# A change to a kernel

A Trainium2 kernel in raw Bass. Each change is traced through the code before it is run; then its result is given, and at the end why.

## The inputs

The reference program's inputs, by name, type and shape:

~~~text
x: float32 [1, 1024, 128]
ctx_1024: float32 [1, 6404, 128]
mask_BxSxS2_bk1: bool [1, 1024, 6404]
L0_xattn_Wq: float32 [128, 128]
L0_xattn_bq: float32 [128]
L0_xattn_Wk: float32 [128, 128]
L0_xattn_bk: float32 [128]
L0_xattn_Wv: float32 [128, 128]
L0_xattn_bv: float32 [128]
L0_xattn_Wo: float32 [128, 128]
L0_xattn_bo: float32 [128]
L0_ffn_gate_w: float32 [8, 128]
L0_ffn_w1: float32 [512, 8, 128]
L0_ffn_b1: float32 [8, 512]
L0_ffn_w2: float32 [128, 8, 512]
L0_ffn_b2: float32 [8, 128]
~~~

## The kernel

This version passes the check below. Parts that the changes do not touch are left out, as marked.

~~~python
import concourse.bass as bass
from concourse import mybir
from contextlib import ExitStack
F32 = mybir.dt.float32
BF16 = mybir.dt.bfloat16
U8 = mybir.dt.uint8
U16 = mybir.dt.uint16
I32 = mybir.dt.int32
ACT = mybir.ActivationFunctionType
ALU = mybir.AluOpType
AX = mybir.AxisListType
P = 128
S, D, H = 1024, 128, 16
HD = D // H
S2 = 6404
E, F = 8, 512
QT = S // P
FT = F // P
T = -(-S2 // P)
PAD = T * P - S2
KW = T * P
SCALE = float(HD) ** -0.5
BIG = 2.0 ** 100
# ... lines 24 to 29 stand in the diff
        def sb(name, shape, dt):
            return es.enter_context(nc.sbuf_tensor(name, shape, dt))
        def sem(name):
            return es.enter_context(nc.semaphore(name))
        kparts_dram = nc.dram_tensor("kparts_dram", (3, P, P), BF16, kind="Internal").ap()
        qparts_dram = nc.dram_tensor("qparts_dram", (3, P, S), BF16, kind="Internal").ap()
        mask_u8 = sb("mask_u8", [P, QT, KW], U8)
        ctx_sb = sb("ctx_sb", [P, T, D], F32)
        x_sb = sb("x_sb", [P, QT, D], F32)
        arenaA = sb("arenaA", [P, 4096], F32)
        arenaB = sb("arenaB", [P, 4, 1024], F32)
        qS = sb("qS", [P, H, S], BF16)
        arenaC = sb("arenaC", [P, 1664], F32)
        wT = sb("wT", [P, 4, D], F32)
# ... lines 44 to 46 left out
        w1T = sb("w1T", [P, E, FT, P], F32)
        w2T = sb("w2T", [P, E, FT, D], F32)
        brow = sb("brow", [1, 4, D], F32)
        ones = sb("ones", [P, 512], F32)
        ident = sb("ident", [P, P], F32)
        identb = sb("identb", [P, P], BF16)
        nbig = sb("nbig", [P, P], BF16)
        maskT = sb("maskT", [P, 2, S], BF16)
        stat = sb("stat", [P, 6, QT], F32)
        cbuf = sb("cbuf", [P, D], F32)
        cT = sb("cT", [P, P], F32)
        kres = sb("kres", [P, 2, P], F32)
        kparts = sb("kparts", [P, 3, P], BF16)
        knext = sb("knext", [P, H, P], BF16)
# ... lines 61 to 66 stand in the diff
        hot = sb("hot", [64, 64], F32)
        plan = sb("plan", [1, 72], I32)
        s2row = sb("s2row", [1, P], F32)
# ... lines 70 to 76 left out
        tmax = peak[:, 0:128].rearrange("p (h t) -> p h t", t=QT)
        rmax = peak[:, 768:896].rearrange("p (h t) -> p h t", t=QT)
        mres = peak[:, 128:384].rearrange("p (a k) -> p a k", a=2)
        mparts = peak[:, 384:576].bitcast(BF16).rearrange("p (c k) -> p c k", c=3)
        mpT = peak[:, 576:768].bitcast(BF16).rearrange("p (c k) -> p c k", c=3)
        xn = arenaA[:, 0:1024].rearrange("p (t d) -> p t d", d=D)
# ... lines 83 to 88 stand in the diff
        gate_raw = early[0:E, 1536:1664]
        b1_raw = early[0:E, 1664:2176]
# ... lines 91 to 97 stand in the diff
        x2 = after[:, 0:1024].rearrange("p (t d) -> p t d", d=D)
        xn2 = after[:, 1024:2048].rearrange("p (t d) -> p t d", d=D)
        x2T = after[:, 2048:3072]
        ctxq = after[:, 3072:4096].rearrange("p (t d) -> p t d", d=D)
        ctxqT = after[:, 4096:5120]
# ... lines 103 to 108 stand in the diff
        bank = es.enter_context(nc.psum_tensor("bank", [P, 8, 512], F32))
        maskT_ps = bank[:, 7, :].bitcast(BF16)
        b6 = bank[:, 6, :]
        names = ("x_in w_in row_in gate_in b1_in b2_in w1_in w2_in ctx_in ctxpad mask_in pad const ln "
                 "sqrt xnT_ps xT_sb q_ps q_sb qw qr qzero wt_ps wt_sb wtb_ps wtb_sb "
                 "and_ cs cs_ps cs_sb pl_ps pl_sb plan_ready act_ev pe_w acc0 "
# ... lines 115 to 122 stand in the diff
        def _(sp):
            sp.dma_start(x_sb[:, :, :], x.rearrange("a (p t) d -> p (a t) d", t=QT)).then_inc(s["x_in"], 16)
            for i, w in enumerate((Wq, Wk, Wv, Wo)):
# ... lines 126 to 131 stand in the diff
            sp.wait_ge(s["q_sb"], 4)
            sp.dma_start(qparts_dram.rearrange("c p q -> p c q"), qparts[:, :, :]).then_inc(s["qw"], 16)
            sp.wait_ge(s["qw"], 16)
            sp.wait_ge(s["qzero"], 1)
            for c in range(NC):
                sp.dma_start(qS[c * HD:(c + 1) * HD, :, :],
                             qparts_dram[c // 3, :, :].rearrange("(h d) q -> d h q", d=HD)).then_inc(s["qr"], 16)
            def key_rows(i, chain, written, read, copied):
                sp.wait_ge(chain, i * 4 + 4)
                sp.dma_start(kparts_dram.rearrange("c p k -> p c k"), kparts[:, :, :]).then_inc(written, 16)
                sp.wait_ge(written, i * 16 + 16)
                sp.sem_inc(s["sp_at"], 1)
                sp.wait_ge(copied, i + 1)
                for c in range(NC):
                    sp.dma_start(knext[c * HD:(c + 1) * HD, :, :],
                                 kparts_dram[c % 3, :, :].rearrange("(h d) k -> d h k", d=HD)).then_inc(read, 16)
# ... lines 148 to 171 stand in the diff
            nc.gpsimd.memset(ident[:, :], 0.0).then_inc(s["const"], 1)
            pool.wait_ge(s["const"], 1)
            nc.gpsimd.affine_select(out=ident[:, :], in_=ident[:, :], compare_op=ALU.not_equal, fill=1.0,
                                    base=0, pattern=[[-1, P]], channel_multiplier=1).then_inc(s["const"], 1)
            nc.gpsimd.memset(ones[:, :], 1.0).then_inc(s["const"], 1)
            nc.gpsimd.memset(s2row[:, :], float(S2)).then_inc(s["const"], 1)
            pool.wait_ge(s["const"], 4)
            nc.gpsimd.tensor_copy(identb[:, :], ident[:, :]).then_inc(s["const"], 1)
            nc.gpsimd.memset(nbig[:, :], 0.0).then_inc(s["const"], 1)
            nc.gpsimd.memset(tri[:, :], 1.0).then_inc(s["const"], 1)
            pool.wait_ge(s["const"], 7)
            nc.gpsimd.affine_select(out=nbig[:, :], in_=nbig[:, :], compare_op=ALU.not_equal, fill=-BIG,
                                    base=0, pattern=[[-1, P]], channel_multiplier=1).then_inc(s["const"], 1)
            nc.gpsimd.affine_select(out=tri[:, :], in_=tri[:, :], compare_op=ALU.is_gt, fill=0.0,
                                    base=0, pattern=[[1, 64]], channel_multiplier=-1).then_inc(s["const"], 1)
            nc.gpsimd.iota(iota_s[:, :], [[1, 64]], base=0, channel_multiplier=0,
                           allow_small_or_imprecise_dtypes=True).then_inc(s["const"], 1)
            nc.gpsimd.iota(iota_p[:, :], [[0, 1]], base=0, channel_multiplier=1,
                           allow_small_or_imprecise_dtypes=True).then_inc(s["const"], 1)
            nc.gpsimd.iota(iota_e[:, :], [[0, QT], [1, E]], base=0, channel_multiplier=0,
                           allow_small_or_imprecise_dtypes=True).then_inc(s["const"], 1)
            nc.gpsimd.memset(mask_u8[:, :, 0:PAD], 1).then_inc(s["pad"], 1)
            nc.gpsimd.memset(ctx_sb[:, 0, :], 0.0).then_inc(s["ctxpad"], 1)
            pool.wait_ge(s["ctxpad"], 1)
            pool.dma_start(ctx_sb[PAD:P, 0, :], ctx_in[0, 0:P - PAD, :]).then_inc(s["ctx_in"], 16)
            nc.gpsimd.memset(qS[64:P, :, :].bitcast(F32), 0.0).then_inc(s["qzero"], 1)
# ... lines 198 to 213 stand in the diff
                pool.wait_ge(ct, i + 1)
# ... lines 215 to 226 stand in the diff
            c = [0]
            def step(ins):
                c[0] += 1
                ins.then_inc(done, 1)
                dve.wait_ge(done, c[0])
            mean, var, root, inv, t1 = (stat[:, k, :] for k in range(5))
            step(nc.vector.tensor_reduce(mean, xin, axis=AX.X, op=ALU.add))
# ... lines 234 to 245 left out
        def parts3(dve, dst, src, res, chain, base):
            nc.vector.tensor_copy(dst[0], src).then_inc(chain, 1)
            dve.wait_ge(chain, base + 1)
            nc.vector.tensor_tensor(res[0], src, dst[0], ALU.subtract).then_inc(chain, 1)
            dve.wait_ge(chain, base + 2)
            nc.vector.tensor_copy(dst[1], res[0]).then_inc(chain, 1)
            dve.wait_ge(chain, base + 3)
            nc.vector.tensor_tensor(dst[2], res[0], dst[1], ALU.subtract).then_inc(chain, 1)
        @block.vector
        def _(dve):
            dve.wait_ge(s["x_in"], 16)
            layer_norm(dve, x_sb[:, :, :], xn, sq, s["ln"], s["sqrt"])
            for k in range(2):
                dve.wait_ge(s["xnT_ps"], k + 1)
                nc.vector.tensor_copy(xT[:, 512 * k:512 * k + 512], bank[:, k, :]).then_inc(s["xT_sb"], 1)
# ... lines 261 to 276 stand in the diff
                dve.wait_ge(s["and_"], c)
                nc.vector.tensor_tensor(av[:, :, 0:w], av[:, :, 0:w], av[:, :, w:2 * w], ALU.bitwise_and).then_inc(s["and_"], 1)
                c += 1
            dve.wait_ge(s["and_"], c)
            ab = and_acc[:, :].bitcast(U8).rearrange("p (t b) -> p t b", b=P)[:, :, 0:4]
            nc.vector.tensor_reduce(cnt4[:, :], ab, axis=AX.X, op=ALU.add).then_inc(s["pl_sb"], 1)
            dve.wait_ge(s["pl_ps"], 1)
            nc.vector.tensor_scalar(tcol[0:T, 0:1], b6[0:T, 0:1], 4.0 * P - 0.5, None, ALU.is_lt).then_inc(s["pl_sb"], 1)
            dve.wait_ge(s["pl_ps"], 2)
            nc.vector.tensor_copy(tcol[0:T, 1:2], b6[0:T, 1:2]).then_inc(s["pl_sb"], 1)
            dve.wait_ge(s["pl_sb"], 3)
# ... lines 288 to 295 stand in the diff
            dve.wait_ge(s["cs_ps"], 2)
            nc.vector.tensor_copy(vsrow[:, :], b6[0:1, 256:384]).then_inc(s["cs_sb"], 1)
# ... lines 298 to 341 stand in the diff
                key_parts(i, s["ct"], s["ctsb"], s["kv"], s["kch"])
            def key_copy(i):
                dve.wait_ge(s["kr"], i * 144 + 144)
                nc.vector.tensor_copy(kcur[:, :, :], knext[:, :, :]).then_inc(s["kc"], 1)
# ... lines 346 to 348 left out
            def value_copy():
                nc.vector.tensor_copy(vcur[:, :, 0:HD], b6[:, 2 * P:3 * P].rearrange("p (h d) -> p h d", d=HD)).then_inc(s["vc"], 1)
            def add(i, k):
                dve.wait_ge(s["pv"], i * 8 + k + 3)
                dve.wait_ge(s["ac"], i * 8 + k + 2)
# ... lines 354 to 360 stand in the diff
            value_copy()
            mask_copy(0)
            with dve.Fori(0, n) as i:
                for k in range(8):
                    if k >= 1:
                        add(i, k - 1)
# ... lines 367 to 370 left out
                    if k == 6:
                        dve.wait_ge(s["qk"], i * 16 + 16)
                        key_copy(i + 1)
                add(i, 7)
                value_copy()
            dve.wait_ge(s["ac"], n * 8 + 2)
            nc.vector.memset(stat[:, 5, :], 0.0).then_inc(s["fin_x"], 1)
            for hf in range(2):
# ... lines 379 to 385 stand in the diff
                if hf:
                    dve.wait_ge(s["u_dve"], 5)
                nc.vector.tensor_scalar(flag, U[:, :, HD], 0.0, None, ALU.is_equal).then_inc(s["u_dve"], 1)
                dve.wait_ge(s["u_dve"], c0 + 1)
                nc.vector.scalar_tensor_tensor(weight, flag, float(S2), U[:, :, HD], ALU.mult, ALU.add).then_inc(s["u_dve"], 1)
# ... lines 391 to 393 left out
                last.then_inc(s["u_dve"], 1)
                dve.wait_ge(s["u_dve"], c0 + 3)
                nc.vector.tensor_tensor(cq, tmp, U[:, :, 0:HD], ALU.add)
                nc.vector.reciprocal(inv, weight).then_inc(s["u_dve"], 1)
                dve.wait_ge(s["u_dve"], c0 + 4)
                nc.vector.tensor_tensor(cq, cq, over(inv), ALU.mult).then_inc(s["u_dve"], 1)
# ... lines 400 to 438 left out
            for k in range(2):
                dve.wait_ge(s["gT_ps"], k + 1)
                nc.vector.tensor_copy(epi_e[:, 512 * k:512 * k + 512], bank[0:E, k, :]).then_inc(s["gT_sb"], 1)
            dve.wait_ge(s["b2ps"], 1)
            nc.vector.tensor_tensor(x2, x2, bank[:, 2:4, :].rearrange("p a (t d) -> p (a t) d", d=D), ALU.add).then_inc(s["yacc"], 1)
            for e in range(E):
                for t in range(QT):
                    dve.wait_ge(s["yps"], e * QT + t + 1)
                    dve.wait_ge(s["yacc"], max(1, (e - 1) * QT + t + 2))
                    last = nc.vector.scalar_tensor_tensor(x2[:, t, :], bank[:, 6 + t % 2, 0:P], ge[9][:, t, e:e + 1], x2[:, t, :],
                                                          ALU.mult, ALU.add).then_inc(s["yacc"], 1)
        @block.scalar
        def _(act):
            act.wait_ge(s["ln"], 6)
            nc.scalar.activation(stat[:, 2, :], stat[:, 1, :], ACT.Sqrt).then_inc(s["sqrt"], 1)
            act.wait_ge(s["wt_ps"], 1)
            nc.scalar.activation(wT[:, :, :], bank[:, 4, :].rearrange("p (a b) -> p a b", a=4), ACT.Copy).then_inc(s["wt_sb"], 1)
# ... lines 456 to 465 stand in the diff
            with act.Fori(0, n) as i:
                for u in range(16):
                    act.wait_ge(s["qk"], i * 16 + u + 1)
# ... lines 469 to 476 stand in the diff
                for k in range(2 * FT):
                    c = e * 2 * FT + k
                    act.wait_ge(s["hps"], c + 1)
                    if e >= 2 and k == 0:
                        act.wait_ge(s["yps"], (e - 1) * QT)
                    nc.scalar.activation(hT[:, e % 2, k // 2, 512 * (k % 2):512 * (k % 2) + 512], bank[:, 4 + c % 2, :],
                                         ACT.Gelu_apprx_tanh, bias=b1T[:, k // 2, e:e + 1]).then_inc(s["hact"], 1)
        @block.tensor
        def _(pe):
            mm = nc.tensor.matmul
            pe.wait_ge(s["const"], 12)
# ... lines 488 to 498 left out
            for k in range(2):
                pe.wait_ge(s["xT_sb"], k + 1)
                mm(bank[:, 2 + k, :], wT[:, 0, :], xT[:, 512 * k:512 * k + 512], start=True, stop=False)
                last = mm(bank[:, 2 + k, :], brow[0:1, 0, :], ones[0:1, :], start=False, stop=True)
            last.then_inc(s["q_ps"], 1)
            pe.wait_ge(s["gate_in"], 16)
            pe.wait_ge(s["b1_in"], 16)
            last = nc.tensor.transpose(bank[:, 5, 0:E], gate_raw[:, :], ident[0:E, 0:E])
            for a in range(FT):
# ... lines 508 to 523 stand in the diff
            mm(b6[0:T, 1:2], tri[0:T, 0:T], tcol[0:T, 0:1], start=True, stop=True).then_inc(s["pl_ps"], 1)
# ... lines 525 to 530 stand in the diff
            mm(b6[0:1, 256:384], csT[:, :], wT[:, 2, :], start=True, stop=True).then_inc(s["cs_ps"], 1)
            pe.wait_ge(s["cs_sb"], 3)
            mm(b6[:, 384:512], ones[0:1, 0:P], vsrow[0:1, :], start=True, stop=False)
            mm(b6[:, 384:512], s2row[0:1, :], brow[0:1, 2, :], start=False, stop=True).then_inc(s["cs_ps"], 1)
            pe.wait_ge(s["cs_sb"], 4)
            pe.wait_ge(s["plan_ready"], 1)
            pe.wait_ge(s["pl_sb"], 5)
            n = pe.value_load(plan[0:1, 64:65], min_val=1, max_val=T)
            def project(i, cb, ct, ctsb, kv, values):
                pe.wait_ge(cb, i + 1)
                nc.tensor.transpose(b6[:, 0:P], cbuf[:, :], ident[:, :]).then_inc(ct, 1)
                pe.wait_ge(ctsb, i + 1)
                mm(b6[:, P:2 * P], wT[:, 1, :], cT[:, :], start=True, stop=False)
                last = mm(b6[:, P:2 * P], brow[0:1, 1, :], ones[0:1, 0:P], start=False, stop=True)
                if values:
                    mm(b6[:, 2 * P:3 * P], cT[:, :], wT[:, 2, :], start=True, stop=False)
# ... lines 547 to 578 stand in the diff
            def scores(i, u, ui, tile_of):
                pe.wait_ge(s["ex"], i * 16 + ui + 1)
                kk = u // 2
                for a in range(2):
# ... lines 583 to 585 left out
                    last = mm(o, kcur[:, h, :], qS[:, h, cols], start=False, stop=True)
                last.then_inc(s["qk"], 1)
            def mask_turn(i):
                pe.wait_ge(s["mb"], i + 1)
                for t in range(QT):
                    last = nc.tensor.transpose(maskT_ps[:, t * P:(t + 1) * P], mbf[:, t, :], identb[:, :])
# ... lines 592 to 598 stand in the diff
            scores(0, 1, 1, 0)
            with pe.Fori(0, n) as i:
                for k in range(8):
# ... lines 602 to 607 left out
                    pe.wait_ge(s["ac"], i * 8 + k + 1)
                    if k == 0:
                        pe.wait_ge(s["vc"], i + 1)
                    for j in range(4):
                        last = mm(bank[32 * j:32 * j + 32, 4 + k % 2, :], vcur[:, 4 * (k // 2) + j, :],
                                  arenaB[:, (2 * k + j // 2) % 4, 512 * (j % 2):512 * (j % 2) + 512], start=True, stop=True,
                                  tile_position=(0, 32 * j))
                    last.then_inc(s["pv"], 1)
                    if k == 1:
# ... lines 617 to 622 stand in the diff
                for t in range(4):
                    for gg in range(4):
                        q = (4 * hf + t) * P
                        last = nc.tensor.transpose(bank[:, 4 * hf + t, gg * P:(gg + 1) * P], accU[:, gg, q:q + P], ident[:, :])
                last.then_inc(s["u_ps"], 1)
            for t in range(QT):
                pe.wait_ge(s["u_dve"], 5 * (t // 4) + 5)
# ... lines 630 to 641 stand in the diff
                if t % 4 == 3:
                    last.then_inc(s["x2T_ps"], 1)
            pe.wait_ge(s["x2T_sb"], 2)
            for t in range(QT):
                last = mm(bank[:, 2, t * E:(t + 1) * E], x2T[:, t * P:(t + 1) * P], gateT[:, :], start=True, stop=True)
            last.then_inc(s["lg"], 1)
            def up(e):
                for k in range(2 * FT):
                    c = e * 2 * FT + k
                    if c >= 2:
                        pe.wait_ge(s["hact"], c - 1)
                    mm(bank[:, 4 + c % 2, :], w1T[:, e, k // 2, :], x2T[:, 512 * (k % 2):512 * (k % 2) + 512],
                       start=True, stop=True).then_inc(s["hps"], 1)
# ... lines 655 to 696 left out
~~~

## The check

Each version is built for the chip and then run in the instruction-level simulator with its race detector on. The run must end, and the outputs must be finite and agree with the reference within bounds. A version can fail by a data race, a semaphore race, a deadlock, NaN or inf, wrong values, a read of memory that it has not written, or a refusal by the build. The simulator fills memory that was never written with NaN and refuses most reads of bytes that still belong to an earlier tile. The race detector takes semaphore waits and drains, with what follows from them, as order. Queue order serves between TensorE's matmuls and transposes, except in the row-tile case below; on another engine it does not order a compute instruction's write after an earlier compute instruction's read, whatever the distance. It also counts as data races, when nothing orders them, two engines on one PSUM bank and 32-partition quadrant, reads included; two matmuls from different row tiles of one tiling mode into one bank and quadrant; and two Pool instructions in which different Q7 cores both read or both write the same 16 partitions, the cores being counted from each operand's start partition. A wait on an engine's compute instruction covers its earlier compute instructions. Most reads of SBUF or PSUM bytes last written under another tensor's name are refused, padding included.

## Change 1, to the kernel above

~~~diff
--- before.py
+++ after.py
@@ -24,6 +24,9 @@
 EPS = 1e-5
 GATE_STEPS = 18
 NC = 9
+CHUNKS = -(-T // 4)
+BOUND = 40.0
+CTX_CUTS = [(1, 12), (12, 24), (24, 36), (36, T)]
 SHIFT_ROW = 96
 def build(nc, x, ctx_in, mask, Wq, bq, Wk, bk, Wv, bv, Wo, bo, gate_w, w1, b1, w2, b2, out):
     with ExitStack() as es:
@@ -61,6 +64,9 @@
         vcur = sb("vcur", [P, H, 32], F32)
         cnt4 = sb("cnt4", [P, T], F32)
         tcol = sb("tcol", [64, 4], F32)
+        headsel = sb("headsel", [P, H], F32)
+        norms = sb("norms", [H, 24], F32)
+        bound = sb("bound", [1, 4], F32)
         tri = sb("tri", [64, 64], F32)
         iota_s = sb("iota_s", [64, 64], F32)
         iota_p = sb("iota_p", [64, 1], F32)
@@ -83,6 +89,7 @@
         sq = arenaA[:, 1024:2048].rearrange("p (t d) -> p t d", d=D)
         qres = [arenaA[:, 1024:2048]]
         qparts = arenaA[:, 2048:3584].bitcast(BF16).rearrange("p (c q) -> p c q", c=3)
+        ctx_cT = w2T[:, :, :, :].rearrange("p e a d -> p (e a d)")[:, 0:1024].rearrange("p (b k) -> p b k", b=2)
         early = w2T[:, :, :, :].rearrange("p e a d -> p (e a d)")
         xT = early[:, 0:1024]
         wraw = early[:, 1024:1536].rearrange("p (a d) -> p a d", a=4)
@@ -91,7 +98,7 @@
         and_acc = arenaC[:, 0:KW // 4].bitcast(I32)
         kcur = arenaC[:, 0:1024].bitcast(BF16).rearrange("p (h k) -> p h k", h=H)
         mbf = arenaC[:, 1024:1536].bitcast(BF16).rearrange("p (t k) -> p t k", t=QT)
-        w2raw = arenaA[:, :].rearrange("p (e f) -> p e f", e=E)
+        w2raw = qS[:, 0:8, :].rearrange("p h q -> p (h q)").bitcast(F32).rearrange("p (e f) -> p e f", e=E)
         accU = arenaA[:, :].rearrange("p (g q) -> p g q", g=4)
         w1raw = arenaB[:, :, :].rearrange("p a (e d) -> p a e d", e=E)
         after = ctx_sb[:, :, :].rearrange("p t d -> p (t d)")
@@ -103,6 +110,7 @@
         sq2 = after[:, 5120:6144].rearrange("p (t d) -> p t d", d=D)
         g = after[:, 5120:5888].rearrange("p (a b) -> p a b", a=12)
         epi_e = after[0:E, 3072:4096]
+        squares = early[:, 2176:3200].rearrange("p (b k) -> p b k", b=2)
         hT = mask_u8[:, :, :].rearrange("p t k -> p (t k)").bitcast(F32)[:, 0:8192].rearrange(
             "p (b t q) -> p b t q", b=2, t=FT)
         maskw = mask_u8[:, :, :].bitcast(I32)
@@ -115,8 +123,9 @@
                  "m_cb m_ct m_ctsb m_kv m_kch m_kw m_kr m_kc m_mb m_qk m_red m_max m_fin m_finT m_finsb shift "
                  "cb ct ctsb kv kch kw kr kc vc mb mt mc qk ex pv ac "
                  "u_ps u_dve cq_ps cq_sb at_ps x2s ln2 sqrt2 x2T_ps x2T_sb lg gt gtexp gT_ps gT_sb "
-                 "hps hact yps yacc b2ps moe outs kinit vinit fin_x sp_at pool_at").split()
+                 "hps hact yps yacc b2ps moe outs kinit vinit fin_x sp_at pool_at dve_at pe_at hs qn_ps qn kn_ps kn bd bd_ps bd_sqrt bd_row kones sqr cc_ps cc_sb kk_ps qk_end").split()
         s = {n: sem(n) for n in names}
+        ctx_in_s = [sem(f"ctx_in{k}") for k in range(len(CTX_CUTS))]
         mask_in = [sem(f"mask_in{t}") for t in range(QT)]
         block = es.enter_context(nc.Block())
         @block.sync
@@ -126,6 +135,9 @@
                 sp.dma_start(wraw[:, i, :], w).then_inc(s["w_in"], 16)
             for i, b in enumerate((bq, bk, bv, bo)):
                 sp.dma_start(brow[0:1, i, :], b.rearrange("(a n) -> a n", a=1)).then_inc(s["row_in"], 16)
+            c = ctx_in[0, P - PAD:S2, :].rearrange("(t p) d -> p t d", p=P)
+            for k, (t0, t1) in enumerate(CTX_CUTS):
+                sp.dma_start(ctx_sb[:, t0:t1, :], c[:, t0 - 1:t1 - 1, :]).then_inc(ctx_in_s[k], 16)
             m = mask.rearrange("a (p t) k -> p (a t) k", t=QT)
             for t in range(QT):
                 sp.dma_start(mask_u8[:, t, PAD:KW], m[:, t, :]).then_inc(mask_in[t], 16)
@@ -148,24 +160,30 @@
             sp.wait_ge(s["plan_ready"], 1)
             n = sp.value_load(plan[0:1, 64:65], min_val=1, max_val=T)
             sp.wait_ge(s["kinit"], 1)
-            with sp.Fori(0, n + 1) as i:
-                key_rows(i, s["m_kch"], s["m_kw"], s["m_kr"], s["m_kc"])
-            sp.wait_ge(s["m_kr"], n * 144 + 144)
-            sp.sem_inc(s["sp_at"], 1)
-            for c in range(3):
-                sp.wait_ge(s["m_finsb"], 1)
-                sp.dma_start(qS[SHIFT_ROW + c:SHIFT_ROW + c + 1, :, :].rearrange("a h (t q) -> a (h t) q", q=P),
-                             mpT[:, c, :]).then_inc(s["shift"], 16)
+            general = sp.value_load(plan[0:1, 65:66], min_val=0, max_val=1)
+            with sp.If(general):
+                with sp.Fori(0, n + 1) as i:
+                    key_rows(i, s["m_kch"], s["m_kw"], s["m_kr"], s["m_kc"])
+                sp.wait_ge(s["m_kr"], n * 144 + 144)
+                sp.sem_inc(s["sp_at"], 1)
+                for c in range(3):
+                    sp.wait_ge(s["m_finsb"], 1)
+                    sp.dma_start(qS[SHIFT_ROW + 1 + c:SHIFT_ROW + 2 + c, :, :].rearrange("a h (t q) -> a (h t) q", q=P),
+                                 mpT[:, c, :]).then_inc(s["shift"], 16)
             with sp.Fori(0, n + 1) as i:
                 key_rows(i, s["kch"], s["kw"], s["kr"], s["kc"])
+            sp.wait_ge(s["ac"], n * 8 + 2)
+            sp.sem_inc(s["sp_at"], 1)
+            sp.wait_ge(s["vc"], n + 1)
+            sp.sem_inc(s["sp_at"], 1)
+            sp.wait_ge(s["qk_end"], 1)
+            sp.dma_start(w1raw, w1.rearrange("(a p) e d -> p a e d", p=P)).then_inc(s["w1_in"], 16)
+            sp.dma_start(w2raw, w2).then_inc(s["w2_in"], 16)
             sp.wait_ge(s["yacc"], E * QT + 1)
             sp.dma_start(out.rearrange("a (p t) d -> p (a t) d", t=QT), x2).then_inc(s["outs"], 16)
             sp.wait_ge(s["outs"], 16)
         @block.gpsimd
         def _(pool):
-            pool.dma_start(ctx_sb[:, 1:T, :], ctx_in[0, S2 - (T - 1) * P:S2, :].rearrange("(t p) d -> p t d", p=P)
-                           ).then_inc(s["ctx_in"], 16)
-            pool.dma_start(w1raw, w1.rearrange("(a p) e d -> p a e d", p=P)).then_inc(s["w1_in"], 16)
             pool.dma_start(gate_raw[:, :], gate_w).then_inc(s["gate_in"], 16)
             pool.dma_start(b1_raw[:, :], b1).then_inc(s["b1_in"], 16)
             pool.dma_start(b2_sb[:, :], b2).then_inc(s["b2_in"], 16)
@@ -198,16 +216,14 @@
             pool.wait_ge(s["qzero"], 1)
             nc.gpsimd.memset(knext[64:P, :, :].bitcast(F32), 0.0).then_inc(s["qzero"], 1)
             pool.wait_ge(s["qzero"], 2)
-            nc.gpsimd.memset(knext[SHIFT_ROW:SHIFT_ROW + 3, :, :], 1.0).then_inc(s["kinit"], 1)
-            pool.wait_ge(s["kinit"], 1)
+            nc.gpsimd.memset(knext[SHIFT_ROW:SHIFT_ROW + 4, :, :], 1.0).then_inc(s["kones"], 1)
+            pool.wait_ge(s["kones"], 1)
+            nc.gpsimd.memset(qS[SHIFT_ROW:SHIFT_ROW + 1, :, :], 1.0).then_inc(s["qzero"], 1)
+            pool.wait_ge(s["qzero"], 3)
             nc.gpsimd.memset(vcur[:, :, :], 0.0).then_inc(s["qzero"], 1)
-            pool.wait_ge(s["qzero"], 3)
+            pool.wait_ge(s["qzero"], 4)
             nc.gpsimd.memset(vcur[:, :, HD:HD + 1], 1.0).then_inc(s["vinit"], 1)
-            pool.wait_ge(s["wtb_sb"], 8)
-            pool.wait_ge(s["qw"], 16)
-            pool.dma_start(w2raw, w2.rearrange("d e f -> d e f")).then_inc(s["w2_in"], 16)
             pool.wait_ge(s["plan_ready"], 1)
-            pool.wait_ge(s["ctx_in"], 32)
             n = pool.value_load(plan[0:1, 64:65], min_val=1, max_val=T)
             def tile_in(i, cb, ct, mb, mask_used, per_tile):
                 tile = pool.value_load(plan[0:1, bass.ds(i, 1)], min_val=0, max_val=T - 1)
@@ -215,12 +231,14 @@
                 nc.gpsimd.tensor_copy(cbuf[:, :], ctx_sb[:, bass.ds(tile, 1), :].rearrange("p a d -> p (a d)")).then_inc(cb, 1)
                 pool.wait_ge(mask_used, i * per_tile + 1)
                 nc.gpsimd.tensor_copy(mbf[:, :, :], mask_u8[:, :, bass.ds(tile * P, P)]).then_inc(mb, 1)
-            with pool.Fori(0, n + 1) as i:
-                tile_in(i, s["m_cb"], s["m_ct"], s["m_mb"], s["m_qk"], 16)
-            pool.wait_ge(s["m_ct"], n + 2)
-            pool.sem_inc(s["pool_at"], 1)
-            pool.wait_ge(s["m_mb"], n + 1)
-            pool.sem_inc(s["pool_at"], 1)
+            general = pool.value_load(plan[0:1, 65:66], min_val=0, max_val=1)
+            with pool.If(general):
+                with pool.Fori(0, n + 1) as i:
+                    tile_in(i, s["m_cb"], s["m_ct"], s["m_mb"], s["m_qk"], 16)
+                pool.wait_ge(s["m_ct"], n + 2)
+                pool.sem_inc(s["pool_at"], 1)
+                pool.wait_ge(s["m_mb"], n + 1)
+                pool.sem_inc(s["pool_at"], 1)
             with pool.Fori(0, n + 1) as i:
                 tile_in(i, s["cb"], s["ct"], s["mb"], s["mt"], 1)
         def layer_norm(dve, xin, xout, scratch, done, sqrt_done):
@@ -261,16 +279,30 @@
             dve.wait_ge(s["q_ps"], 1)
             qp = bank[:, 2:4, :].rearrange("p a b -> p (a b)")
             parts3(dve, [qparts[:, k, :] for k in range(3)], qp, [qres[0]], s["q_sb"], 0)
+            dve.wait_ge(s["const"], 12)
+            nc.vector.tensor_reduce(headsel[:, :], ident[:, :].rearrange("p (h d) -> p h d", d=HD), axis=AX.X, op=ALU.add).then_inc(s["hs"], 1)
+            dve.wait_ge(s["qn_ps"], 1)
+            nc.vector.tensor_reduce(norms[:, 16:18], bank[0:H, 6:8, :], axis=AX.X, op=ALU.max).then_inc(s["qn"], 1)
+            def key_norms(c):
+                dve.wait_ge(s["kn_ps"], c + 1)
+                nc.vector.tensor_reduce(norms[:, c:c + 1], bank[0:H, 2 + c % 2, 0:min(512, KW - 512 * c)], axis=AX.X, op=ALU.max).then_inc(s["kn"], 1)
             dve.wait_ge(s["pad"], 1)
             dve.wait_ge(mask_in[0], 16)
             for t in range(1, QT):
                 dve.wait_ge(mask_in[t], 16)
                 if t > 1:
                     dve.wait_ge(s["and_"], t - 1)
+                for k in range(2 * t - 2, 2 * t if t < QT - 1 else CHUNKS):
+                    key_norms(k)
                 nc.vector.tensor_tensor(and_acc[:, :], maskw[:, 0, :] if t == 1 else and_acc[:, :], maskw[:, t, :],
                                         ALU.bitwise_and).then_inc(s["and_"], 1)
             c = QT - 1
             w = P // 4
+            dve.wait_ge(s["kn"], CHUNKS)
+            nc.vector.tensor_reduce(norms[:, 18:19], norms[:, 0:CHUNKS], axis=AX.X, op=ALU.max).then_inc(s["bd"], 1)
+            nc.vector.tensor_reduce(norms[:, 19:20], norms[:, 16:18], axis=AX.X, op=ALU.max).then_inc(s["bd"], 1)
+            dve.wait_ge(s["bd"], 2)
+            nc.vector.tensor_tensor(norms[:, 20:21], norms[:, 18:19], norms[:, 19:20], ALU.mult).then_inc(s["bd"], 1)
             av = and_acc[:, :].rearrange("p (t w) -> p t w", w=w)
             while w > 1:
                 w //= 2
@@ -288,8 +320,14 @@
             nc.vector.tensor_scalar(hot[0:T, :], iota_s[0:T, :], tcol[0:T, 1:2], tcol[0:T, 0:1], ALU.is_equal, ALU.mult).then_inc(s["pl_sb"], 1)
             dve.wait_ge(s["pl_ps"], 3)
             nc.vector.tensor_copy(plan[0:1, 0:64], b6[0:1, 64:128]).then_inc(s["pl_sb"], 1)
-            nc.vector.tensor_scalar(plan[0:1, 64:65], b6[0:1, 128:129], 1.0, None, ALU.max).then_inc(s["plan_ready"], 1)
-            dve.wait_ge(s["ctx_in"], 32)
+            nc.vector.tensor_scalar(plan[0:1, 64:65], b6[0:1, 128:129], 1.0, None, ALU.max).then_inc(s["pl_sb"], 1)
+            dve.wait_ge(s["bd_ps"], 1)
+            nc.vector.tensor_reduce(bound[:, 0:1], b6[0:1, 144:160], axis=AX.X, op=ALU.max).then_inc(s["bd"], 1)
+            dve.wait_ge(s["bd_sqrt"], 1)
+            nc.vector.tensor_scalar(bound[:, 2:3], bound[:, 1:2], BOUND / SCALE, None, ALU.is_le).then_inc(s["bd"], 1)
+            dve.wait_ge(s["bd"], 5)
+            nc.vector.tensor_scalar(plan[0:1, 65:66], bound[:, 2:3], -1.0, 1.0, ALU.mult, ALU.add).then_inc(s["bd"], 1)
+            nc.vector.scalar_tensor_tensor(bound[:, 3:4], bound[:, 1:2], -1.0, bound[:, 2:3], ALU.mult, ALU.mult).then_inc(s["plan_ready"], 1)
             nc.vector.tensor_reduce(csum[:, :], ctx_sb[:, :, :].rearrange("p t d -> p d t"), axis=AX.X, op=ALU.add).then_inc(s["cs_sb"], 1)
             dve.wait_ge(s["cs_ps"], 1)
             nc.vector.tensor_copy(csT[:, :], b6[:, 200:201]).then_inc(s["cs_sb"], 1)
@@ -298,44 +336,50 @@
             dve.wait_ge(s["cs_ps"], 3)
             nc.vector.tensor_copy(vsumB[:, :], b6[:, 384:512]).then_inc(s["cs_sb"], 1)
             dve.wait_ge(s["plan_ready"], 1)
+            dve.wait_ge(s["bd_row"], 1)
+            dve.wait_ge(s["kones"], 1)
+            nc.vector.tensor_copy(knext[SHIFT_ROW:SHIFT_ROW + 1, :, :].rearrange("p h k -> p (h k)"), bank[SHIFT_ROW:SHIFT_ROW + 1, 7, 0:1].broadcast_to([1, H * P])).then_inc(s["kinit"], 1)
             n = dve.value_load(plan[0:1, 64:65], min_val=1, max_val=T)
-            nc.vector.memset(rmax[:, :, :], -4.0 * BIG).then_inc(s["m_max"], 1)
             def key_parts(i, ct, ctsb, kv, kch):
                 dve.wait_ge(ct, i + 2)
                 nc.vector.tensor_copy(cT[:, :], b6[:, 0:P]).then_inc(ctsb, 1)
                 dve.wait_ge(kv, i + 1)
                 parts3(dve, [kparts[:, k, :] for k in range(3)], b6[:, P:2 * P], [kres[:, 0, :]], kch, i * 4)
-            dve.sem_inc(s["m_kc"], 1)
-            dve.sem_inc(s["m_red"], 2)
-            def key_parts_max(i):
-                key_parts(i, s["m_ct"], s["m_ctsb"], s["m_kv"], s["m_kch"])
-            key_parts_max(0)
-            with dve.Fori(0, n) as i:
-                dve.wait_ge(s["m_kr"], i * 144 + 144)
-                dve.wait_ge(s["m_qk"], i * 16 + 1)
-                nc.vector.tensor_copy(kcur[:, :, :], knext[:, :, :]).then_inc(s["m_kc"], 1)
-                for u in range(16):
-                    t, hh = u // 2, u % 2
-                    dve.wait_ge(s["m_qk"], i * 16 + u + 2)
-                    if u == 0:
-                        dve.wait_ge(s["m_max"], i + 1)
-                    nc.vector.tensor_reduce(tmax[:, 8 * hh:8 * hh + 8, t], bank[:, 2 * hh:2 * hh + 2, :].rearrange("p a (h k) -> p (a h) k", k=P),
-                                            axis=AX.X, op=ALU.max).then_inc(s["m_red"], 1)
-                    if u == 3:
-                        dve.wait_ge(s["m_kw"], i * 16 + 16)
-                        key_parts_max(i + 1)
-                dve.wait_ge(s["m_red"], i * 16 + 18)
-                nc.vector.tensor_tensor(rmax[:, :, :], rmax[:, :, :], tmax[:, :, :], ALU.max).then_inc(s["m_max"], 1)
-            dve.wait_ge(s["m_max"], n + 1)
-            m2 = rmax[:, :, :].rearrange("p h t -> p (h t)")
-            nc.vector.tensor_scalar(mres[:, 0, :], m2, -BIG / 4, -1.0, ALU.max, ALU.mult).then_inc(s["m_fin"], 1)
-            dve.wait_ge(s["m_fin"], 1)
-            parts3(dve, [mparts[:, k, :] for k in range(3)], mres[:, 0, :], [mres[:, 1, :]], s["m_fin"], 1)
-            dve.wait_ge(s["m_finT"], 1)
-            nc.vector.tensor_copy(mpT[:, :, :], bank[:, 0, 0:192].bitcast(BF16).rearrange("p (c q) -> p c q", c=3)).then_inc(s["m_finsb"], 1)
-            dve.wait_ge(s["m_kr"], n * 144 + 144)
-            dve.wait_ge(s["shift"], 48)
-            dve.wait_ge(s["wtb_ps"], 16)
+            general = dve.value_load(plan[0:1, 65:66], min_val=0, max_val=1)
+            with dve.If(general):
+                nc.vector.memset(rmax[:, :, :], -4.0 * BIG).then_inc(s["m_max"], 1)
+                dve.sem_inc(s["m_kc"], 1)
+                dve.sem_inc(s["m_red"], 2)
+                def key_parts_max(i):
+                    key_parts(i, s["m_ct"], s["m_ctsb"], s["m_kv"], s["m_kch"])
+                key_parts_max(0)
+                with dve.Fori(0, n) as i:
+                    dve.wait_ge(s["m_kr"], i * 144 + 144)
+                    dve.wait_ge(s["m_qk"], i * 16 + 1)
+                    nc.vector.tensor_copy(kcur[:, :, :], knext[:, :, :]).then_inc(s["m_kc"], 1)
+                    for u in range(16):
+                        t, hh = u // 2, u % 2
+                        dve.wait_ge(s["m_qk"], i * 16 + u + 2)
+                        if u == 0:
+                            dve.wait_ge(s["m_max"], i + 1)
+                        nc.vector.tensor_reduce(tmax[:, 8 * hh:8 * hh + 8, t], bank[:, 2 * hh:2 * hh + 2, :].rearrange("p a (h k) -> p (a h) k", k=P),
+                                                axis=AX.X, op=ALU.max).then_inc(s["m_red"], 1)
+                        if u == 3:
+                            dve.wait_ge(s["m_kw"], i * 16 + 16)
+                            key_parts_max(i + 1)
+                    dve.wait_ge(s["m_red"], i * 16 + 18)
+                    nc.vector.tensor_tensor(rmax[:, :, :], rmax[:, :, :], tmax[:, :, :], ALU.max).then_inc(s["m_max"], 1)
+                dve.wait_ge(s["m_max"], n + 1)
+                m2 = rmax[:, :, :].rearrange("p h t -> p (h t)")
+                nc.vector.tensor_scalar(mres[:, 0, :], m2, -BIG / 4, -1.0, ALU.max, ALU.mult).then_inc(s["m_fin"], 1)
+                dve.wait_ge(s["m_fin"], 1)
+                parts3(dve, [mparts[:, k, :] for k in range(3)], mres[:, 0, :], [mres[:, 1, :]], s["m_fin"], 1)
+                dve.wait_ge(s["m_finT"], 1)
+                nc.vector.tensor_copy(mpT[:, :, :], bank[:, 0, 0:192].bitcast(BF16).rearrange("p (c q) -> p c q", c=3)).then_inc(s["m_finsb"], 1)
+                dve.wait_ge(s["m_kr"], n * 144 + 144)
+                dve.wait_ge(s["shift"], 48)
+                dve.wait_ge(s["m_kw"], n * 16 + 16)
+                dve.sem_inc(s["dve_at"], 1)
             nc.vector.memset(arenaA[:, :], 0.0).then_inc(s["ac"], 1)
             dve.sem_inc(s["kc"], 1)
             def parts(i):
@@ -354,7 +398,6 @@
                 a = accU[:, k // 2, 512 * (k % 2):512 * (k % 2) + 512]
                 nc.vector.tensor_tensor(a, bank[:, 4 + k % 2, :], a, ALU.add).then_inc(s["ac"], 1)
             dve.sem_inc(s["ac"], 1)
-            dve.wait_ge(s["m_kw"], n * 16 + 16)
             parts(0)
             key_copy(0)
             dve.wait_ge(s["vinit"], 1)
@@ -379,7 +422,7 @@
                 dve.wait_ge(s["u_ps"], hf + 1)
                 U = bank[:, 4 * hf:4 * hf + 4, :].rearrange("p t (k c) -> p (t k) c", c=32)
                 c0 = 5 * hf
-                flag, weight, inv, tmp = (arenaB[:, 2 + (k == 3), 64 * (k % 3):64 * (k % 3) + (512 if k == 3 else 64)] for k in range(4))
+                flag, weight, inv, tmp = (after[:, 5120 + 64 * k:5120 + 64 * k + (512 if k == 3 else 64)] for k in range(4))
                 cq = ctxq[:, 4 * hf:4 * hf + 4, :].rearrange("p t (h c) -> p (t h) c", c=HD)
                 tmp = tmp.rearrange("p (k c) -> p k c", c=HD)
                 over = lambda a: a.rearrange("p (k a) -> p k a", a=1).broadcast_to([P, 64, HD])
@@ -456,10 +499,24 @@
             act.wait_ge(s["wt_ps"], 2)
             nc.scalar.activation(gateT[:, :], bank[:, 5, 0:E], ACT.Copy).then_inc(s["wt_sb"], 1)
             nc.scalar.activation(b1T[:, :, :], bank[:, 5, 64:64 + FT * E].rearrange("p (a e) -> p a e", a=FT), ACT.Copy).then_inc(s["wt_sb"], 1)
-            for k in range(16):
-                act.wait_ge(s["wtb_ps"], k + 1)
-                dst = w1T[:, k % 8, :, :] if k < 8 else w2T[:, k - 8, :, :]
-                nc.scalar.activation(dst, bank[:, 4 + k % 2, :].rearrange("p (a b) -> p a b", a=FT), ACT.Copy).then_inc(s["wtb_sb"], 1)
+            act.wait_ge(s["q_ps"], 1)
+            for k in range(2):
+                nc.scalar.activation(squares[:, k, :], bank[:, 2 + k, :], ACT.Square).then_inc(s["sqr"], 1)
+            for c in range(CHUNKS + 1):
+                if c < CHUNKS:
+                    w = min(512, KW - 512 * c)
+                    act.wait_ge(s["cc_ps"], c + 1)
+                    nc.scalar.activation(ctx_cT[:, c % 2, 0:w], bank[:, c % 2, 0:w], ACT.Copy).then_inc(s["cc_sb"], 1)
+                if c >= 1:
+                    w = min(512, KW - 512 * (c - 1))
+                    act.wait_ge(s["kk_ps"], c)
+                    if c < 3:
+                        act.wait_ge(s["qn_ps"], 1)
+                    else:
+                        act.wait_ge(s["kn_ps"], c - 2)
+                    nc.scalar.activation(squares[:, (c - 1) % 2, 0:w], bank[:, 6 + (c - 1) % 2, 0:w], ACT.Square).then_inc(s["sqr"], 1)
+            act.wait_ge(s["bd"], 4)
+            nc.scalar.activation(bound[:, 1:2], bound[:, 0:1], ACT.Sqrt, scale=1.01).then_inc(s["bd_sqrt"], 1)
             act.wait_ge(s["plan_ready"], 1)
             n = act.value_load(plan[0:1, 64:65], min_val=1, max_val=T)
             act.sem_inc(s["ex"], 2)
@@ -469,8 +526,13 @@
                     act.wait_ge(s["pv"], i * 8 + u // 2 + 1)
                     nc.scalar.activation(arenaB[:, u % 4, :], bank[:, 2 * (u % 2):2 * (u % 2) + 2, :].rearrange("p a b -> p (a b)"),
                                          ACT.Exp, scale=SCALE).then_inc(s["ex"], 1)
-            act.wait_ge(s["ln2"], 6)
-            nc.scalar.activation(stat[:, 2, :], stat[:, 1, :], ACT.Sqrt).then_inc(s["sqrt2"], 1)
+            for k in range(16):
+                act.wait_ge(s["wtb_ps"], k + 1)
+                dst = w1T[:, k % 8, :, :] if k < 8 else w2T[:, k - 8, :, :]
+                nc.scalar.activation(dst, bank[:, 6 + k % 2, :].rearrange("p (a b) -> p a b", a=FT), ACT.Copy).then_inc(s["wtb_sb"], 1)
+                if k == 7:
+                    act.wait_ge(s["ln2"], 6)
+                    nc.scalar.activation(stat[:, 2, :], stat[:, 1, :], ACT.Sqrt).then_inc(s["sqrt2"], 1)
             act.wait_ge(s["gt"], 2)
             nc.scalar.activation(g[:, 1, :], g[:, 0, :], ACT.Exp).then_inc(s["gtexp"], 1)
             for e in range(E):
@@ -508,16 +570,39 @@
                 last = nc.tensor.transpose(bank[:, 5, 64 + a * E:64 + (a + 1) * E], b1_raw[:, a * P:(a + 1) * P], ident[0:E, 0:E])
             last.then_inc(s["wt_ps"], 1)
             pe.wait_ge(s["wt_sb"], 3)
-            pe.wait_ge(s["w1_in"], 16)
-            for k in range(16):
-                if k >= 2:
-                    pe.wait_ge(s["wtb_sb"], k - 1)
-                if k == 8:
-                    pe.wait_ge(s["w2_in"], 16)
-                for a in range(FT):
-                    src = w1raw[:, a, k, :] if k < 8 else w2raw[:, k - 8, a * P:(a + 1) * P]
-                    last = nc.tensor.transpose(bank[:, 4 + k % 2, a * P:(a + 1) * P], src, ident[:, :])
-                last.then_inc(s["wtb_ps"], 1)
+            pe.wait_ge(s["hs"], 1)
+            for k in range(2):
+                pe.wait_ge(s["sqr"], k + 1)
+                last = mm(bank[0:H, 6 + k, :], headsel[:, :], squares[:, k, :], start=True, stop=True)
+            last.then_inc(s["qn_ps"], 1)
+            pe.wait_ge(s["qn"], 1)
+            pe.wait_ge(s["q_sb"], 4)
+            pe.wait_ge(s["ctx_in"], 16)
+            cuts = {t0: k for k, (t0, _) in enumerate(CTX_CUTS)}
+            for c in range(CHUNKS + 2):
+                if c < CHUNKS:
+                    tiles = range(4 * c, min(4 * c + 4, T))
+                    if c >= 2:
+                        pe.wait_ge(s["cc_sb"], c - 1)
+                    for t in tiles:
+                        if t in cuts:
+                            pe.wait_ge(ctx_in_s[cuts[t]], 16)
+                        last = nc.tensor.transpose(bank[:, c % 2, (t - 4 * c) * P:(t - 4 * c + 1) * P], ctx_sb[:, t, :], ident[:, :])
+                    last.then_inc(s["cc_ps"], 1)
+                if 1 <= c <= CHUNKS:
+                    w = min(512, KW - 512 * (c - 1))
+                    pe.wait_ge(s["cc_sb"], c)
+                    if c >= 3:
+                        pe.wait_ge(s["sqr"], c)
+                    mm(bank[:, 6 + (c - 1) % 2, 0:w], wT[:, 1, :], ctx_cT[:, (c - 1) % 2, 0:w], start=True, stop=False)
+                    mm(bank[:, 6 + (c - 1) % 2, 0:w], brow[0:1, 1, :], ones[0:1, 0:w], start=False, stop=True).then_inc(s["kk_ps"], 1)
+                if c >= 2:
+                    w = min(512, KW - 512 * (c - 2))
+                    pe.wait_ge(s["sqr"], c + 1)
+                    if c >= 4:
+                        pe.wait_ge(s["kn"], c - 3)
+                    mm(bank[0:H, 2 + (c - 2) % 2, 0:w], headsel[:, :], squares[:, (c - 2) % 2, 0:w], start=True, stop=True).then_inc(s["kn_ps"], 1)
+            pe.wait_ge(s["sqr"], CHUNKS + 2)
             pe.wait_ge(s["pl_sb"], 1)
             mm(b6[0:T, 0:1], cnt4[:, :], ones[:, 0:1], start=True, stop=True).then_inc(s["pl_ps"], 1)
             pe.wait_ge(s["pl_sb"], 2)
@@ -525,6 +610,10 @@
             pe.wait_ge(s["pl_sb"], 4)
             mm(b6[0:1, 64:128], iota_p[0:T, :], hot[0:T, :], start=True, stop=True)
             mm(b6[0:1, 128:129], tcol[0:T, 0:1], ones[0:T, 0:1], start=True, stop=True).then_inc(s["pl_ps"], 1)
+            pe.wait_ge(s["bd"], 3)
+            mm(b6[0:1, 144:160], norms[:, 20:21], ident[0:H, 0:H], start=True, stop=True).then_inc(s["bd_ps"], 1)
+            pe.wait_ge(s["plan_ready"], 1)
+            mm(bank[:, 7, 0:1], ones[0:1, 0:P], bound[0:1, 3:4], start=True, stop=True).then_inc(s["bd_row"], 1)
             pe.wait_ge(s["cs_sb"], 1)
             mm(b6[:, 200:201], csum[:, :], ones[:, 0:1], start=True, stop=True).then_inc(s["cs_ps"], 1)
             pe.wait_ge(s["cs_sb"], 2)
@@ -547,32 +636,36 @@
                     last = mm(b6[:, 2 * P:3 * P], ones[0:1, 0:P], brow[0:1, 2, :], start=False, stop=True)
                 last.then_inc(kv, 1)
             pe.wait_ge(s["qr"], 16 * NC)
-            pe.wait_ge(s["qzero"], 1)
-            pe.sem_inc(s["m_ct"], 1)
-            pe.sem_inc(s["m_qk"], 1)
-            project(0, s["m_cb"], s["m_ct"], s["m_ctsb"], s["m_kv"], False)
-            with pe.Fori(0, n) as i:
-                pe.wait_ge(s["m_kc"], i + 2)
-                pe.wait_ge(s["m_mb"], i + 1)
-                for u in range(16):
-                    t, hh = u // 2, u % 2
-                    pe.wait_ge(s["m_red"], i * 16 + u + 1)
-                    for a in range(2):
-                        o = bank[:, 2 * hh + a, :]
-                        mm(o, nbig[:, :], mbf[:, t, :].rearrange("p (a k) -> p a k", a=1).broadcast_to([P, 4, P]), start=True, stop=False)
-                        for b in range(4):
-                            h = 8 * hh + 4 * a + b
-                            last = mm(o[:, b * P:(b + 1) * P], qS[:, h, t * P:(t + 1) * P], kcur[:, h, :], start=False, stop=(b == 3))
-                    last.then_inc(s["m_qk"], 1)
-                    if u == 3:
-                        pe.wait_ge(s["m_kch"], i * 4 + 4)
-                        project(i + 1, s["m_cb"], s["m_ct"], s["m_ctsb"], s["m_kv"], False)
-            pe.wait_ge(s["m_fin"], 5)
-            pt = bank[:, 0, 0:192].bitcast(BF16)
-            for c in range(3):
-                last = nc.tensor.transpose(pt[:, c * P:(c + 1) * P], mparts[:, c, :], identb[:, :])
-            last.then_inc(s["m_finT"], 1)
-            pe.wait_ge(s["m_kch"], n * 4 + 4)
+            pe.wait_ge(s["qzero"], 4)
+            general = pe.value_load(plan[0:1, 65:66], min_val=0, max_val=1)
+            with pe.If(general):
+                pe.sem_inc(s["m_ct"], 1)
+                pe.sem_inc(s["m_qk"], 1)
+                project(0, s["m_cb"], s["m_ct"], s["m_ctsb"], s["m_kv"], False)
+                with pe.Fori(0, n) as i:
+                    pe.wait_ge(s["m_kc"], i + 2)
+                    pe.wait_ge(s["m_mb"], i + 1)
+                    for u in range(16):
+                        t, hh = u // 2, u % 2
+                        pe.wait_ge(s["m_red"], i * 16 + u + 1)
+                        for a in range(2):
+                            o = bank[:, 2 * hh + a, :]
+                            mm(o, nbig[:, :], mbf[:, t, :].rearrange("p (a k) -> p a k", a=1).broadcast_to([P, 4, P]), start=True, stop=False)
+                            for b in range(4):
+                                h = 8 * hh + 4 * a + b
+                                last = mm(o[:, b * P:(b + 1) * P], qS[:, h, t * P:(t + 1) * P], kcur[:, h, :], start=False, stop=(b == 3))
+                        last.then_inc(s["m_qk"], 1)
+                        if u == 3:
+                            pe.wait_ge(s["m_kch"], i * 4 + 4)
+                            project(i + 1, s["m_cb"], s["m_ct"], s["m_ctsb"], s["m_kv"], False)
+                pe.wait_ge(s["m_fin"], 5)
+                pt = bank[:, 0, 0:192].bitcast(BF16)
+                for c in range(3):
+                    last = nc.tensor.transpose(pt[:, c * P:(c + 1) * P], mparts[:, c, :], identb[:, :])
+                last.then_inc(s["m_finT"], 1)
+                pe.wait_ge(s["m_kch"], n * 4 + 4)
+                pe.wait_ge(s["shift"], 48)
+                pe.sem_inc(s["pe_at"], 1)
             pe.sem_inc(s["ct"], 1)
             pe.sem_inc(s["pv"], 2)
             pe.sem_inc(s["mt"], 1)
@@ -592,7 +685,6 @@
                 last.then_inc(s["mt"], 1)
             project(0, s["cb"], s["ct"], s["ctsb"], s["kv"], True)
             mask_turn(0)
-            pe.wait_ge(s["shift"], 48)
             pe.wait_ge(s["kc"], 2)
             pe.wait_ge(s["mc"], 1)
             scores(0, 0, 0, 0)
@@ -617,6 +709,7 @@
                         pe.wait_ge(s["kch"], i * 4 + 4)
                         project(i + 1, s["cb"], s["ct"], s["ctsb"], s["kv"], True)
                         mask_turn(i + 1)
+            nc.tensor.matmul(b6[0:1, 508:509], ones[0:1, 0:1], ones[0:1, 0:1], start=True, stop=True).then_inc(s["qk_end"], 1)
             pe.wait_ge(s["ac"], n * 8 + 2)
             pe.wait_ge(s["vc"], n + 1)
             for hf in range(2):
@@ -630,12 +723,26 @@
                 last = nc.tensor.transpose(bank[:, t // 4, (t % 4) * P:(t % 4 + 1) * P], ctxq[:, t, :], ident[:, :])
                 if t % 4 == 3:
                     last.then_inc(s["cq_ps"], 1)
+            def expert_weights():
+                pe.wait_ge(s["w1_in"], 16)
+                for k in range(16):
+                    if k >= 2:
+                        pe.wait_ge(s["wtb_sb"], k - 1)
+                    if k == 0:
+                        pe.wait_ge(s["u_dve"], 10)
+                    if k == 8:
+                        pe.wait_ge(s["w2_in"], 16)
+                    for a in range(FT):
+                        src = w1raw[:, a, k, :] if k < 8 else w2raw[:, k - 8, a * P:(a + 1) * P]
+                        last = nc.tensor.transpose(bank[:, 6 + k % 2, a * P:(a + 1) * P], src, ident[:, :])
+                    last.then_inc(s["wtb_ps"], 1)
             for t in range(QT):
                 pe.wait_ge(s["cq_sb"], t // 4 + 1)
                 o = bank[:, 2 + t // 4, (t % 4) * P:(t % 4 + 1) * P]
                 mm(o, ctxqT[:, t * P:(t + 1) * P], wT[:, 3, :], start=True, stop=False)
                 last = mm(o, ones[0:1, 0:P], brow[0:1, 3, :], start=False, stop=True)
             last.then_inc(s["at_ps"], 1)
+            expert_weights()
             pe.wait_ge(s["ln2"], 12)
             for t in range(QT):
                 last = nc.tensor.transpose(bank[:, t // 4, (t % 4) * P:(t % 4 + 1) * P], xn2[:, t, :], ident[:, :])
~~~

### Trace

1. Hunks in order.
   - Constants: CHUNKS = 13 (T = 51, KW = 6528, PAD = 124), BOUND, CTX_CUTS.
   - New SBUF `headsel`, `norms`, `bound`: 64 + 96 + 16 bytes per partition.
   - Views: `ctx_cT` = early 0:1024; `w2raw` moves from arenaA to qS heads 0 to 7; `squares` = early 2176:3200.
   - New semaphores, with four `ctx_in_s`.
   - SP: context loads in four cuts; the max pass under `If`; w1 and w2 loaded after attention.
   - Pool: three loads removed; knext rows 96:100 and qS row 96 set to 1; max pass under `If`.
   - DVE: `headsel`, q norms from banks 6 and 7, key norms from banks 2 and 3, bound chain, knext row 96, max pass under `If`; U temporaries move to `after`.
   - ACT: Square of banks 2 and 3, chunk loop over banks 0, 1, 6, 7, bound Sqrt; weight copies moved late.
   - PE: q norm, chunk loop, bound matmuls in banks 6 and 7, max pass under `If`, `qk_end`, `expert_weights` on banks 6 and 7.

2. Context cuts. Source rows P-PAD = 4 to 6404 are 6400 rows, or 50 tiles; cuts (1,12), (12,24), (24,36), (36,51) write tiles 1 to 50 from c tiles 0 to 49. Tile 0 has the memset, then the Pool DMA of rows 124:128 bringing `ctx_in` to 16. PE waits `ctx_in` 16 and each cut at its first tile. The dropped DVE wait on `ctx_in` 32 is replaced through `kn_ps`: DVE's 13th key norm follows every PE transpose, which follows all cuts. Pool reads after `plan_ready`, which is later still. This closes.

3. q norm. PE writes q into banks 2 and 3, then `last.then_inc(s["q_ps"], 1)`. Who reads those banks next?
   DVE: `dve.wait_ge(s["q_ps"], 1)`, then `parts3(...)` with `qp = bank[:, 2:4, :]`. Its first tensor_copy and its first subtract both read banks 2 and 3 on 128 partitions.
   ACT: `act.wait_ge(s["q_ps"], 1)`, then for k = 0, 1 `activation(squares[:, k, :], bank[:, 2 + k, :], ACT.Square)`.
   Does another wait separate them? ACT's earlier waits are `wt_ps` 1 and 2, both incremented by PE. Neither depends on `q_sb`. The DVE side waits only on `chain` = `q_sb`, which its own instructions increment, and on nothing that ACT raises after `q_ps`. Its next wait that ACT can influence is `qn_ps`, after parts3. PE joins them with `wait_ge(s["sqr"], k + 1)` and `wait_ge(s["q_sb"], 4)`, but only for its own later writes.
   So for k = 0 ACT reads bank 2 in all four quadrants with no order against DVE's two reads of banks 2 and 3. The Trainium skill's PSUM page states that reads of one bank and quadrant by ScalarE and VectorE collide, with no arbitration, and the check counts reads. The fault stands on every schedule as a missing order.

4. Chunk loop, PE. For c = 0, 1 PE transposes into banks 0 and 1. For c = 2 it waits `cc_sb` 1, ACT's copy of chunk 0; at c = 12, `cc_sb` 11, chunk 10, same bank. The last chunk has 3 tiles and w = 384. For kk, at c = 3 it waits `sqr` 3, where 2 are q squares and the third is chunk 0, the previous user of bank 6. At c = 13 it waits `sqr` 13, chunk 10, and writes chunk 12 into bank 6. The norms matmul at c = 2 waits `sqr` 3; at c = 14, `sqr` 15 and `kn` 11, which frees bank 2 from chunk 10. Banks 2 and 3 are free of q readers by `q_sb` 4 and `sqr` 2.

5. Chunk loop, ACT. At iteration c it writes `ctx_cT` slot c%2; the matmul of chunk c-2 was awaited as `kk_ps` c-1 in iteration c-1. `squares` slot (c-1)%2 at c = 3 waits `kn_ps` 1, and at c = 13 `kn_ps` 11, the norms of chunk 10. At c = 1, 2 it waits `qn_ps`. `ctx_cT` overlays xT, whose last reader is before `q_ps`. Are banks 6 and 7 free of the q norm? PE waits `qn` 1. All of this closes.

6. Can DVE starve this loop? For t = 1 it takes chunks 0 and 1, for t = 6 chunks 10 and 11, for t = 7 chunk 12: `range(12, 13)`. Thirteen in all, and PE only lags by `kn` c-3, so no cycle appears. Then `bd` 1, 2, 3 follow `kn` 13, and that wait also covers the earlier `qn` write.

7. Bound matmul in bank 6. PE's third plan step is `mm(b6[0:1, 128:129], ...).then_inc(s["pl_ps"], 1)`. DVE then waits `pl_ps` 3 and reads `b6[0:1, 64:128]` and `b6[0:1, 128:129]`. PE's next lines are `pe.wait_ge(s["bd"], 3)` and `mm(b6[0:1, 144:160], norms[:, 20:21], ...)`. When does `bd` reach 3? DVE increments it before the AND tree `while w > 1`, hence before `cnt4` (`pl_sb` 1). PE has already waited `pl_sb` 4, so `bd` 3 gives no new order. The formerly next PE wait was `cs_sb` 1, raised by DVE after its plan reads. Now the matmul writes bank 6, quadrant 0, unordered against both DVE reads. The columns are disjoint, but the PSUM page says a different address in the same bank and quadrant still collides. This is a second certain fault of the same class.

8. Bound values. `bd` 4 is the reduce, ACT's Sqrt reads it and raises `bd_sqrt`; `bd` 5 is the flag, plan column 65 is `bd` 6, and `plan_ready` follows on DVE, covering it. The PE broadcast into bank 7 comes after `sqr` 15 and `plan_ready`. knext row 96 is copied after `bd_row` and `kones`; start partition 96 on both sides. No read of unwritten bytes appears: qS row 96 is memset and PE waits `qzero` 4.

9. Max pass. SP, Pool, DVE and PE load `plan[65]` and branch alike. The `m_kw` wait moved inside the `If` with its increments, and PE's `shift` wait also moved inside. Rows 97 to 99 are zeros in qS when skipped, so the ones in knext add nothing. This closes.

10. Late weights. SP waits `ac` n*8+2, `vc` n+1 and `qk_end` before overwriting arenaB and qS; `qk_end` follows the last score matmuls in PE order. The U temporaries no longer use arenaB. `expert_weights` uses banks 6 and 7 after `u_dve` 10. ACT stops at k == 7 for `ln2` 6, which depends on the `at_ps` path raised before `expert_weights`; no cycle is visible in the printed lines.

11. Finding. Both faults are PSUM bank conflicts with no order. The ACT Square against DVE parts3 on banks 2 and 3 is met first, early in the kernel; the bound matmul against DVE's plan reads in bank 6 follows. Neither depends on a left-out line. Nothing earlier suggests a refusal or hang, so the forecast is a data race.

Verdict before the run: it fails with a data race (chance of passing: 3 in 100).

### Result

The version failed with a data race.

~~~text
PsumBankConflict: PSUM bank conflict (core 0): Activation READ(bank) and the earlier DVE READ(bank) both use PSUM bank 2, partitions 0-31, and nothing orders them: the earlier instruction is DVE instruction #15 and engine Activation is only synchronized with DVE instructions through #14.
Prior Instruction I-382 : DVE TensorCopy wait:S[q_ps]>=1 out=[dt.bfloat16@arenaA_set+4096:[[8192, 128], [1, 1024]]] in=[dt.float32@bank_set+1024:[[4096, 128], [1, 1024]]]  update:S[q_sb]++1
Current Instruction I-1089 : ACT Activation wait:S[q_ps]>=1 out=[dt.float32@w2T_set+2176:[[4096, 128], [1, 512]]] in=[dt.float32@bank_set+1024:[[4096, 128], [1, 512]], 0, 1, 0] func=ActivationFunctionType.Square  update:S[sqr]++1
~~~

## Trying a fix

Step 3 found this: I-1089, the Square, reads bank 2 unordered against I-382, DVE #15, the first copy in parts3. Count 2 of `q_sb` ends both DVE reads. Step 7's clash needs `pl_sb` 6; `qk_end` needs the `vc` wait first, and the arenaA memset needs `qw`.

~~~diff
--- before.py
+++ after.py
@@ -381,4 +381,5 @@
                 dve.wait_ge(s["m_kw"], n * 16 + 16)
                 dve.sem_inc(s["dve_at"], 1)
+            dve.wait_ge(s["qw"], 16)
             nc.vector.memset(arenaA[:, :], 0.0).then_inc(s["ac"], 1)
             dve.sem_inc(s["kc"], 1)
@@ -501,4 +502,5 @@
             nc.scalar.activation(b1T[:, :, :], bank[:, 5, 64:64 + FT * E].rearrange("p (a e) -> p a e", a=FT), ACT.Copy).then_inc(s["wt_sb"], 1)
             act.wait_ge(s["q_ps"], 1)
+            act.wait_ge(s["q_sb"], 2)
             for k in range(2):
                 nc.scalar.activation(squares[:, k, :], bank[:, 2 + k, :], ACT.Square).then_inc(s["sqr"], 1)
@@ -612,4 +614,5 @@
             mm(b6[0:1, 128:129], tcol[0:T, 0:1], ones[0:T, 0:1], start=True, stop=True).then_inc(s["pl_ps"], 1)
             pe.wait_ge(s["bd"], 3)
+            pe.wait_ge(s["pl_sb"], 6)
             mm(b6[0:1, 144:160], norms[:, 20:21], ident[0:H, 0:H], start=True, stop=True).then_inc(s["bd_ps"], 1)
             pe.wait_ge(s["plan_ready"], 1)
@@ -710,7 +713,7 @@
                         project(i + 1, s["cb"], s["ct"], s["ctsb"], s["kv"], True)
                         mask_turn(i + 1)
-            nc.tensor.matmul(b6[0:1, 508:509], ones[0:1, 0:1], ones[0:1, 0:1], start=True, stop=True).then_inc(s["qk_end"], 1)
             pe.wait_ge(s["ac"], n * 8 + 2)
             pe.wait_ge(s["vc"], n + 1)
+            nc.tensor.matmul(b6[0:1, 508:509], ones[0:1, 0:1], ones[0:1, 0:1], start=True, stop=True).then_inc(s["qk_end"], 1)
             for hf in range(2):
                 for t in range(4):
~~~

ACT now follows both DVE reads of q, and PE follows both plan reads. The moved `qk_end` matmul follows the last `value_copy` out of bank 6, and the memset follows the DMA that reads qparts even when the max pass is skipped. Each count is raised without help from the new waiter, so no cycle forms. The main risk is a left-out line, likely one that orders the late weights or overlays a buffer. Chance of passing: 76 in 100.

The patched version passed the check.

The version with the four orders passed; no hunk was run alone, and the patched version was not run on a chip. No message shows whether the run skipped the `If`, so the pass may not have tested the new `qw` wait. The patch cures the fault. It gives up the overlap of the Squares with the first two `parts3` instructions. "Each count is raised without help from the new waiter" is false: `pl_sb` 6 needs PE's `pl_ps` 3, `vc` n+1 needs PE's `pv` and `kv`, and `qw` 16 needs DVE's `q_sb` 4. PE and DVE raise these before they wait, so no cycle forms through them. The risk named for left-out lines was a guess.

## Why change 1 failed

The deciding rule is the check's: two engines on one PSUM bank and 32-partition quadrant need an order, reads included. Before the change DVE alone read q there, and PE's next wait, `cs_sb` 1, followed the plan reads.

A chip would be harmed too: the Trainium skill's PSUM page measures such reads as `PSUM_COLLISION` with status 1004 and mostly wrong data. Both engines wait on one semaphore, `q_ps`, and overlap is likely (not run).

The trace in hindsight. The forecast was right; step 3 decided it.
Step 3, "ACT's earlier waits are `wt_ps` 1 and 2": `ln` 6, raised by DVE, is one too; it precedes the copy.
Step 9, "This closes": with the `If` skipped, no printed wait orders DVE's `arenaA` memset after SP's DMA of `qparts`. Before the change Pool waited `qw` 16 ahead of the w2 load, and DVE followed through `wtb_ps` 16. The patched version has DVE wait `qw` 16.
Step 11, "Both faults": the code shows four. Step 10 missed the `qk_end` matmul, which writes bank 6, quadrant 0, before PE waits `vc` n+1, against DVE's last `value_copy`. The patched version moves it behind that wait.
No run reported step 7's conflict or these two.

To carry over. When a second engine is made to read PSUM after the producer's semaphore, order its reads against the first reader's, either way round, wherever the two share a bank and a 32-partition quadrant. When work moves under an `If`, recheck on the skipped path every order its waits used to give.
